# A change to a kernel

A Trainium2 kernel in raw Bass for eight cores. Each change is traced through the code before it is run; then its result is given, and at the end why.

## The inputs

From the reference program:

~~~python
kernel_name = 'mk_seq_postln_d1_jaxref_2048_0b6d9c'
~~~

The reference program's inputs, by name, type and shape, before any split over the cores:

~~~text
L0_attn_x: float32 [4, 2048, 2048]
L0_attn_w_q: float32 [2048, 2048]
L0_attn_w_k: float32 [2048, 2048]
L0_attn_w_v: float32 [2048, 2048]
L0_attn_w_o: float32 [2048, 2048]
L0_attn_gate: float32 [1]
L0_attn_memories: float32 [4, 2048, 2048]
L0_attn_memory_norms: float32 [4, 2048]
L0_ffn_w_up: float32 [4096, 2048]
L0_ffn_w_down: float32 [2048, 4096]
~~~

## The kernel

This version passes the check below. Parts that the changes do not touch are left out, as marked.

~~~python
import math
import numpy as np
import ml_dtypes
from contextlib import ExitStack
import concourse.bass as bass
import concourse.mybir as mybir
from concourse.bass_utils import run_bass_kernel_spmd
F32 = mybir.dt.float32
BF16 = mybir.dt.bfloat16
F8 = mybir.dt.float8e4
ALU = mybir.AluOpType
AX = mybir.AxisListType
AF = mybir.ActivationFunctionType
BF = ml_dtypes.bfloat16
D = 2048
S = 2048
M4 = 4
DI = 4096
NCK = 16
NCI = 32
OWN = 1024
CH = 512
ATT_SCALE = float(128) ** -0.5
LN_EPS = 1e-5
MAGIC = 12582912.0
ATT_EPS = 1e-6
Q_EPS = 1e-5
NB8 = 8
QUNITS = ([(oc, 0) for oc in range(4)] + [(oc, 1) for oc in range(4)]
          + [(oc, lc) for oc in range(4, NCK) for lc in (0, 1)]
          + [(oc, lc) for oc in range(NCK) for lc in (2, 3)])
NQ = len(QUNITS)
NPAIR = 8
NSTEP = 16 * NPAIR
MAG_Q, MAG_KV = 32, 20
def cell_order():
    cells = [("k", 0, n) for n in range(8)] + [("v", 0, n) for n in range(16)]
    for step in range(NSTEP + 2):
        p, t = divmod(step, 16)
        if p < NPAIR - 1:
            cells += [("k", p + 1, t)] if t < 8 else [("v", p + 1, 2 * t - 16), ("v", p + 1, 2 * t - 15)]
        if step % 2 and step >= 3:
            cells.append(("o", (step - 3) // 2, 0))
    return {c: i for i, c in enumerate(cells)}
CELL = cell_order()
NA = 40
def build_program():
    nc = bass.Bass("TRN2", target_bir_lowering=False)
    dt = nc.dram_tensor
# ... lines 50 to 67 left out
    wdn8 = dt("wdn8", [4 * 128, NCI * CH], F8, kind="Internal")
# ... lines 69 to 71 left out
    with root:
        def sem(name):
            return root.enter_context(nc.semaphore(name))
        base = (int(nc.sbuf_base) + 31) // 32 * 32
        def tile(name, parts, cols, dtype, at):
            return nc.alloc_sbuf_tensor_at(name, [parts, cols], dtype, offset=base + at)
        idb = tile("idb", 128, 128, BF16, 212544)
        onerf = tile("onerf", 1, 128, F32, 212000)
        onecf = tile("onecf", 128, 1, F32, 211968)
        gb = tile("gb", 128, 2, F32, 211680)
        wtilb = tile("wtilb", 128, M4, F32, 211648)
        coefb = tile("coefb", 128, 8 * M4, F32, 211520)
        rr = tile("rr", 1, 16, F32, 211456)
        swupb = tile("swupb", 128, 1, F32, 211424)
        swdnb = tile("swdnb", 128, 1, F32, 211392)
        thrup = tile("thrup", 128, 1, F32, 211360)
        thrdn = tile("thrdn", 128, 1, F32, 211328)
        swpart = tile("swpart", 128, 128, F32, 210816)
        swr = tile("swr", 1, 8, F32, 210464)
        mntf = tile("mntf", 128, NCK * M4, F32, 210176)
# ... lines 92 to 112 left out
        pt = [tile("pt0", 128, 16 * 256, BF16, 81920), tile("pt1", 128, 16 * 256, BF16, 90112)]
        pp = [tile("pp%d" % i, 128, S, BF16, 163840 + 4096 * i) for i in range(3)]
        sigT = tile("sigT", 128, NCK * OWN, BF16, 131072)
        scrB1 = tile("scrB1", 128, 2048, F32, 163840)
        scrB2 = tile("scrB2", 128, 2048, F32, 172032)
        membuf = [tile("membuf0", 128, M4 * NCK * 256, BF16, 0),
                  tile("membuf1", 128, M4 * NCK * 256, BF16, 32768)]
        mtok = [tile("mtok0", 128, 8 * 256, BF16, 65536), tile("mtok1", 128, 8 * 256, BF16, 69632)]
        wstA = [tile("wstA0", 128, 2048, F32, 180224), tile("wstA1", 128, 2048, F32, 188416)]
        tnbA = tile("tnbA", 128, 2048, BF16, 196608)
        toutA = [tile("toutA0", 128, 2048, F8, 200704), tile("toutA1", 128, 2048, F8, 202752)]
        wstB = [tile("wstB0", 128, 1024, F32, 114688), tile("wstB1", 128, 1024, F32, 118784)]
        tnbB = tile("tnbB", 128, 1024, BF16, 122880)
        toutB = [tile("toutB0", 128, 1024, F8, 124928), tile("toutB1", 128, 1024, F8, 125952)]
        wos = [tile("wos%d" % i, 128, NCK * CH, BF16, 16384 * i) for i in range(4)]
        yb = [tile("yb0", 128, D, F32, 180224), tile("yb1", 128, D, F32, 188416)]
        mag = tile("mag", 128, D, F32, 196608)
# ... lines 130 to 133 left out
        wdn = [tile("wdn%d" % u, 128, NCI * CH, F8, at) for u, at in enumerate((65536, 81920, 114688, 98304))]
# ... lines 135 to 138 left out
        rqT = [tile("rqT%d" % ss, 128, DI, BF16, 8192 * ss) for ss in range(8)]
        yd = [tile("yd%d" % i, 128, D, F32, 131072 + 8192 * i) for i in range(4)]
        magc = tile("magc", 128, 1, F32, 208896)
        swupb = tile("swupb", 128, 1, F32, 208928)
        swdnb = tile("swdnb", 128, 1, F32, 208960)
        thrup = tile("thrup", 128, 1, F32, 208992)
        thrdn = tile("thrdn", 128, 1, F32, 209024)
        st1 = tile("st1", 128, 48, F32, 209056)
        mv1 = tile("mv1", 128, 16, F32, 209248)
        mv2 = tile("mv2", 128, 16, F32, 209312)
        pm = tile("pm", 128, 16, F32, 209376)
        c8 = [tile("c8_%d" % i, 128, 8, F32, 209440 + 32 * i) for i in range(17)]
        (ve1, sd1, rs1, nb1, mx1, qs1, f1, rm2, hm2, ih2, s2c, hh2, f2, ve2, sd2, rs2, nb2) = c8
        ps_all = root.enter_context(nc.psum_tensor("ps_all", [128, 4096], F32))
        ps = [ps_all[:, i * 512:(i + 1) * 512] for i in range(8)]
        psb_all = ps_all.bitcast(BF16)
        psb = [psb_all[:, i * 1024:(i + 1) * 1024] for i in range(8)]
        v_own, s_own = sem("v_own"), sem("s_own")
        owned = {"v": 0, "s": 0}
        def vset(ins):
            owned["v"] += 1
            ins.then_inc(v_own, 1)
            nc.vector.wait_ge(v_own, owned["v"])
        def sset(ins):
            owned["s"] += 1
            ins.then_inc(s_own, 1)
            nc.scalar.wait_ge(s_own, owned["s"])
# ... lines 166 to 175 left out
        s_mm, mx_v, p_s, n_v, tb_mm, pt_ev = (
            sem(n) for n in ("s_mm", "mx_v", "p_s", "n_v", "tb_mm", "pt_ev"))
        ac_mm, ac_ev = sem("ac_mm"), sem("ac_ev")
        g_sig, g_mm, g_v, sw_red = (sem(n) for n in ("g_sig", "g_mm", "g_v", "sw_red"))
        sg_all = sem("sg_all")
        rel_mm, rel_v, rel_exp, wt_v, wt_mm = (sem(n) for n in ("rel_mm", "rel_v", "rel_exp", "wt_v", "wt_mm"))
        rawt_mm, coef_v = sem("rawt_mm"), sem("coef_v")
        m_mm, m_s, m_v = (sem(n) for n in ("m_mm", "m_s", "m_v"))
        swred_v, swsum_mm, swsc_v, swbc_mm, sw_v = (
            sem(n) for n in ("swred_v", "swsum_mm", "swsc_v", "swbc_mm", "sw_v"))
        t_mm, t_ev = sem("t_mm"), sem("t_ev")
        wa_in, wa_st = [sem("wa_in0"), sem("wa_in1")], [sem("wa_st0"), sem("wa_st1")]
        wb_in, wb_st = [sem("wb_in0"), sem("wb_in1")], [sem("wb_st0"), sem("wb_st1")]
        ta_v, tb_v = sem("ta_v"), sem("tb_v")
        wo_in = [sem("wo_in%d" % i) for i in range(4)]
        wu_in = [sem("wu_in%d" % i) for i in range(8)]
        wd_in = [sem("wd_in%d" % i) for i in range(4)]
# ... lines 193 to 195 left out
        cell_mm, cell_ev = sem("cell_mm"), sem("cell_ev")
# ... lines 197 to 201 left out
        WO, UP, DN = 0, 32, 96
        def bank_of(c):
            return 2 + c % 6
        NB = 2 * (64 - NA)
        def piece(i):
            if i < 32:
                j, c = divmod(i, 4)
                return wup8, wupB, j, c * 2048
            u, c = divmod(i - 32, 8)
            return wdn8, wdnB, u, c * 2048
        def pieces_a(n):
            return max(0, min(NA, NA * (n - 2) // 54))
        def pieces_b(n):
            return min(NB, NB * n // 58)
        areas, last_in, before = [], {0: -1, 1: -1}, []
        for step in range(NSTEP):
            j = step % 8
# ... lines 219 to 223 left out
        def scores(step):
            n = 128 * (step % 8 + 1)
            if len(areas[step]) == 2:
                return ps_all[:, 0:2048].rearrange("p (w c) -> p w c", w=2)[:, :, 0:n]
            a = areas[step][0] * 1024
            return ps_all[:, a:a + 1024].rearrange("p (w c) -> p w c", w=2)[:, :, 0:n]
        pieces_of, piece_end = [], []
        for step in range(NSTEP):
# ... lines 232 to 236 left out
        def pool_program(g):
            def chunk(lc):
                for dq in range(4):
                    g.dma_start(xTb[:, lc * 8192 + dq * 2048: lc * 8192 + (dq + 1) * 2048],
                                xB.ap()[lc * 128:(lc + 1) * 128, dq * 2048:(dq + 1) * 2048]
                                ).then_inc(x_in[lc] if lc else x0_in[dq], 16)
            def query_weights(oc):
                g.dma_start(wq[oc][:], wqB.ap()[oc * 128:(oc + 1) * 128, :]).then_inc(wq_in[oc], 16)
# ... lines 245 to 281 left out
            for ht in range(4):
# ... lines 283 to 285 left out
                                woB.ap()[ht * 128:(ht + 1) * 128, dq * 2048:(dq + 1) * 2048]
                                ).then_inc(wo_in[ht], 16)
                if ht == 1:
                    g.wait_ge(ta_v, NA)
                    for b in range(2):
                        g.dma_start(yb[b][:], x_own.ap()[b * 128:(b + 1) * 128, :]).then_inc(xr_in[b], 16)
            g.wait_ge(wa_st[0], 16 * (NA // 2))
            g.wait_ge(wa_st[1], 16 * (NA // 2))
            for j in range(6):
                if j == 4:
                    g.wait_ge(m_v, 64)
                g.dma_start(wup[j][:], wup8.ap()[j * 128:(j + 1) * 128, :]).then_inc(wu_in[j], 16)
            def keep(b):
                g.wait_ge(x2_s, b + 1)
                g.dma_start(x2d.ap()[b * 128:(b + 1) * 128, :], yb[b % 2][:]).then_inc(x2_st[b % 2], 16)
# ... lines 301 to 307 left out
            for j in (6, 7):
                g.dma_start(wup[j][:], wup8.ap()[j * 128:(j + 1) * 128, :]).then_inc(wu_in[j], 16)
            keep(7)
            g.wait_ge(cell_mm, UP + 32)
            g.dma_start(wdn[0][:], wdn8.ap()[0:128, :]).then_inc(wd_in[0], 16)
            g.wait_ge(wb_st[0], 16 * (48 - NA))
            g.wait_ge(wb_st[1], 16 * (48 - NA))
            g.wait_ge(cell_mm, UP + 48)
            g.dma_start(wdn[1][:, 0:8192], wdn8.ap()[128:256, 0:8192]).then_inc(wd_in[1], 16)
            g.wait_ge(tb_v, NB)
            g.wait_ge(wb_st[0], 16 * (NB // 2))
            g.wait_ge(wb_st[1], 16 * (NB // 2))
            g.dma_start(wdn[2][:], wdn8.ap()[256:384, :]).then_inc(wd_in[2], 16)
            g.wait_ge(cell_mm, DN)
            g.dma_start(wdn[1][:, 8192:16384], wdn8.ap()[128:256, 8192:16384]).then_inc(wd_in[1], 16)
            g.wait_ge(x2_st[0], 64)
            g.wait_ge(x2_st[1], 64)
            g.dma_start(yd[0][:], x2d.ap()[0:128, :]).then_inc(x2_in[0], 16)
            g.dma_start(wdn[3][:], wdn8.ap()[384:512, :]).then_inc(wd_in[3], 16)
            for ss in range(1, 8):
# ... lines 328 to 330 left out
        def sync_program(sy):
# ... lines 332 to 340 left out
            for i in range(128):
# ... lines 342 to 347 left out
                else:
                    rb, chb = divmod(i - 64, 16)
                    part = wdnB.ap()[rb * 128:(rb + 1) * 128, chb * 1024:(chb + 1) * 1024]
                sy.dma_start(swst[buf][:], part).then_inc(sw_in[buf], 16)
            sy.wait_ge(n_v, NSTEP)
            sy.wait_ge(sw_red, 128)
            def fetch_a(i):
                kept, given, row, col = piece(i)
                sy.dma_start(wstA[i % 2][:], given.ap()[row * 128:(row + 1) * 128, col:col + 2048]
                             ).then_inc(wa_in[i % 2], 16)
            fetch_a(0)
            fetch_a(1)
            for i in range(NA):
                kept, given, row, col = piece(i)
                sy.wait_ge(ta_v, i + 1)
                sy.dma_start(kept.ap()[row * 128:(row + 1) * 128, col:col + 2048], toutA[i % 2][:]
                             ).then_inc(wa_st[i % 2], 16)
                if i + 2 < NA:
                    fetch_a(i + 2)
            def fetch_b(i):
                kept, given, row, col = piece(NA + i // 2)
                c0 = col + 1024 * (i % 2)
                sy.dma_start(wstB[i % 2][:], given.ap()[row * 128:(row + 1) * 128, c0:c0 + 1024]
                             ).then_inc(wb_in[i % 2], 16)
            sy.wait_ge(cell_mm, UP)
            fetch_b(0)
            fetch_b(1)
            for i in range(NB):
                kept, given, row, col = piece(NA + i // 2)
                c0 = col + 1024 * (i % 2)
                sy.wait_ge(tb_v, i + 1)
                sy.dma_start(kept.ap()[row * 128:(row + 1) * 128, c0:c0 + 1024], toutB[i % 2][:]
                             ).then_inc(wb_st[i % 2], 16)
                if i + 2 < NB:
                    fetch_b(i + 2)
            for ss in range(8):
                sy.wait_ge(ob_s, ss + 1)
                sy.dma_start(out.ap()[ss * 128:(ss + 1) * 128, :], yd[ss % 4][:]).then_inc(out_st[ss % 4], 16)
            for i in range(4):
                sy.wait_ge(out_st[i], 32)
        def tensor_program(t):
            t.wait_ge(mn_in, 16)
            def raw(n):
                oc, lc = QUNITS[n]
                t.wait_ge(q_ev, n + 1)
                t.matmul(ps[6 + lc][0:M4, 0:CH], mntb[:, oc * M4:(oc + 1) * M4], sig[n % 3][:],
                         start=(oc == 0), stop=(oc == NCK - 1)).then_inc(raw_mm, 1)
# ... lines 395 to 409 left out
            def free_cell(cell):
                i = CELL[cell]
                if i >= 2:
                    t.wait_ge(ac_ev, i - 1)
                return ps[4 + i % 2]
            def keys(p, n):
                hip, st = divmod(n, 4)
                t.wait_ge(k_in, 16 * (p + 1))
                dst = free_cell(("k", p, n))
                for dc in range(NCK):
                    mm = t.matmul(dst[:, 0:CH], kw[:, dc * 256 + hip * 128: dc * 256 + hip * 128 + 128],
                                  xTb[:, st * 8192 + dc * CH: st * 8192 + (dc + 1) * CH],
                                  start=(dc == 0), stop=(dc == NCK - 1))
                mm.then_inc(ac_mm, 1)
            def values(p, kb):
                t.wait_ge(v_in, 16 * (p + 1))
                dst = free_cell(("v", p, kb))
                c0 = (kb // 4) * 8192 + (kb % 4) * 128
                for dc in range(NCK):
                    mm = t.matmul(dst[:, 0:256], xTb[:, c0 + dc * CH: c0 + dc * CH + 128],
                                  vw[:, dc * 256:(dc + 1) * 256], start=(dc == 0), stop=(dc == NCK - 1))
                mm.then_inc(ac_mm, 1)
# ... lines 432 to 473 left out
            def weights_turned(step):
                n = 128 * (step % 8 + 1)
                t.wait_ge(n_v, step + 1)
                for b, s0, s1 in pieces_of[step]:
                    if b >= 2:
                        t.wait_ge(pt_ev, b - 1)
                    for s_ in range(s0, s1):
                        c0 = (s_ % 2) * n + (s_ // 2) * 128
                        mm = t.transpose(psb[6 + b % 2][:, (s_ - s0) * 128:(s_ - s0 + 1) * 128],
                                         pp[step % 3][:, c0:c0 + 128], idb[:])
                    mm.then_inc(tb_mm, 1)
            def outputs(i):
                h, two = divmod(i, 4)
                p = h // 2
                step = 2 * i + 1
                t.wait_ge(pt_ev, piece_end[step])
                dst = free_cell(("o", i, 0))
                blocks = 4 * two + 4
                for s_ in range(blocks):
                    kb = (s_ % 2) * 8 + s_ // 2
                    c0 = 0 if s_ < blocks - 2 else 128
                    mm = t.matmul(dst[:, c0:256], vv[p % 2][:, kb * 256 + (h % 2) * 128: kb * 256 + (h % 2) * 128 + 128],
                                  pt[i % 2][:, s_ * 256 + c0:(s_ + 1) * 256],
                                  start=(s_ == 0), stop=(s_ == blocks - 1))
                mm.then_inc(ac_mm, 1)
# ... lines 499 to 509 left out
                    weights_turned(step - 1)
                if step % 2 and step >= 3:
                    outputs((step - 3) // 2)
            t.wait_ge(pt_ev, piece_end[-1])
            t.wait_ge(swred_v, 1)
            t.matmul(ps[6][0:1, 0:1], pm[:, 0:1], onecf[:, 0:1], start=True, stop=True)
            t.matmul(ps[6][0:1, 1:2], pm[:, 1:2], onecf[:, 0:1], start=True, stop=True).then_inc(swsum_mm, 1)
            t.wait_ge(sig_in, 256)
            t.wait_ge(p_s, NSTEP)
            def turned(oc):
                t.wait_ge(m_v, 8 * (oc // 2 + 1))
                if oc == 0:
                    t.wait_ge(ac_ev, len(CELL))
                if oc >= 2:
                    t.wait_ge(t_ev, oc - 1)
                for ss in range(8):
                    c0 = ss * 256 + (oc % 2) * 128
                    mm = t.transpose(psb[4 + oc % 2][:, ss * 128:(ss + 1) * 128],
                                     mtok[(oc // 2) % 2][:, c0:c0 + 128], idb[:])
                mm.then_inc(t_mm, 1)
            for et in range(8):
                buf = et % 2
                t.wait_ge(mem_in[buf], 64 * (et // 2 + 1))
                for ss in range(8):
# ... lines 534 to 541 left out
                                          membuf[buf][:, (m * NCK + dc) * 256:(m * NCK + dc + 1) * 256],
                                          start=(dc == 0), stop=(dc == NCK - 1))
                    mm.then_inc(m_mm, 1)
                    if n == 1:
                        t.wait_ge(swsc_v, 1)
                        t.matmul(ps[7][:, 0:4], onerf[:, :], swr[0:1, 2:6], start=True, stop=True
                                 ).then_inc(swbc_mm, 1)
                    if et and ss in (2, 5):
                        turned(2 * et - 2 + (ss == 5))
            turned(14)
            turned(15)
            t.wait_ge(t_ev, 16)
            def cell_bank(c):
                if c >= 6:
                    t.wait_ge(cell_ev, c - 5)
                return ps[bank_of(c)]
            def x_turned(ss):
                t.wait_ge(xq_v, ss + 1)
                for h2 in range(2):
                    i = 2 * ss + h2
                    if i >= 2:
                        t.wait_ge(tr_ev, i - 1)
                    for j in range(8):
                        dc = h2 * 8 + j
                        mm = t.transpose(psb[i % 2][:, j * 128:(j + 1) * 128],
                                         xq[:, dc * 128:(dc + 1) * 128], idb[:])
                    mm.then_inc(tr_mm, 1)
# ... lines 569 to 581 left out
            def r_turned(ss, k):
                n = 4 * ss + k
                t.wait_ge(rq_v, n + 1)
                t.wait_ge(tr_ev, 16 + n - 1)
                for j in range(8):
                    mm = t.transpose(psb[n % 2][:, j * 128:(j + 1) * 128],
                                     rq[n % 2][:, j * 128:(j + 1) * 128], idb[:])
                mm.then_inc(tr_mm, 1)
# ... lines 590 to 620 left out
        def scalar_program(s):
# ... lines 622 to 630 left out
            def taken(cell):
                kind, p, n = cell
                i = CELL[cell]
                bank = ps[4 + i % 2]
                if kind == "k":
                    hip, st = divmod(n, 4)
                    dst, given = kT[p % 2][:, hip * S + st * CH: hip * S + (st + 1) * CH], bank[:, 0:CH]
                elif kind == "v":
                    dst, given = vv[p % 2][:, n * 256:(n + 1) * 256], bank[:, 0:256]
                else:
                    h, two = divmod(p, 4)
                    dst, given = lsT[:, h * OWN + two * 256: h * OWN + (two + 1) * 256], bank[:, 0:256]
                s.wait_ge(ac_mm, i + 1)
                s.activation(dst, given, AF.Copy).then_inc(ac_ev, 1)
            def weights_taken(step):
                i, half = divmod(step, 2)
                for b, s0, s1 in pieces_of[step]:
                    s.wait_ge(tb_mm, b + 1)
                    if i >= 2:
                        s.wait_ge(ac_mm, CELL["o", i - 2, 0] + 1)
                    dst = pt[i % 2][:, s0 * 256:s1 * 256].rearrange("p (c w) -> p c w", w=256)
                    s.activation(dst[:, :, half * 128:(half + 1) * 128],
                                 psb[6 + b % 2][:, 0:(s1 - s0) * 128].rearrange("p (c w) -> p c w", w=128), AF.Copy
                                 ).then_inc(pt_ev, 1)
            def rel_weights():
                s.wait_ge(rel_v, 1)
                s.activation(rr[0:1, 9:13], rr[0:1, 5:9], AF.Exp).then_inc(rel_exp, 1)
# ... lines 658 to 663 left out
            for step in range(NSTEP + 3):
# ... lines 665 to 667 left out
                    weights_taken(step - 2)
                if step % 2 == 0 and step >= 4:
                    taken(("o", (step - 4) // 2, 0))
                if more and u >= 8:
                    taken(("v", p + 1, 2 * u - 16))
                if step < NSTEP:
                    n = 128 * (step % 8 + 1)
# ... lines 675 to 695 left out
            def x_taken(ss):
                for h2 in range(2):
                    i = 2 * ss + h2
                    s.wait_ge(tr_mm, i + 1)
                    s.activation(xqT[:, ss * D + h2 * 1024: ss * D + (h2 + 1) * 1024],
                                 psb[i % 2][:, 0:1024], AF.Copy).then_inc(tr_ev, 1)
            s.wait_ge(wa_st[0], 16 * (NA // 2))
            s.wait_ge(wa_st[1], 16 * (NA // 2))
            for b in range(8):
                y = yb[b % 2][:]
                s.wait_ge(l1a_v, b + 1)
# ... lines 707 to 716 left out
            def r_taken(ss, k):
                n = 4 * ss + k
                s.wait_ge(tr_mm, 16 + n + 1)
                s.activation(rqT[ss][:, k * 1024:(k + 1) * 1024], psb[n % 2][:, 0:1024], AF.Copy
                             ).then_inc(tr_ev, 1)
# ... lines 722 to 739 left out
        def vector_program(v):
            def magnitude(i):
                buf = i % 4
                v.wait_ge(sw_in[buf], 16 * (i // 4 + 1))
                v.reduce_sum(swpart[:, i:i + 1], swst[buf][:], AX.X, apply_absolute_value=True
                             ).then_inc(sw_red, 1)
# ... lines 746 to 792 left out
            def divided(step):
                c = step % 4
                n = 128 * (step % 8 + 1)
                v.wait_ge(p_s, step + 1)
                vset(v.reciprocal(rden[:, c:c + 1], den[:, c:c + 1]))
                v.tensor_scalar(pp[step % 3][:, 0:2 * n], pp[step % 3][:, 0:2 * n], rden[:, c:c + 1], gb[:, 1:2],
                                ALU.mult, ALU.mult).then_inc(n_v, 1)
            for step in range(NSTEP):
                c = step % 4
                v.wait_ge(s_mm, step + 1)
                v.tensor_reduce(nmax[:, c:c + 1], scores(step), AX.XY, ALU.max, negate=True).then_inc(mx_v, 1)
                if step:
                    divided(step - 1)
                if mags < 128:
                    magnitude(mags)
                    mags += 1
            divided(NSTEP - 1)
            v.memset(magc[:], MAGIC)
            v.wait_ge(sw_red, 128)
            vset(v.reduce_sum(pm[:, 0:1], swpart[:, 0:64], AX.X))
            v.reduce_sum(pm[:, 1:2], swpart[:, 64:128], AX.X).then_inc(swred_v, 1)
            def gated(oc):
                cols = slice(oc * OWN, (oc + 1) * OWN)
                v.wait_ge(t_mm, oc + 1)
                v.scalar_tensor_tensor(lsT[:, cols], psb[4 + oc % 2][:, 0:1024], gb[:, 0:1], lsT[:, cols],
                                       ALU.mult, ALU.add).then_inc(t_ev, 1)
            def thresholds():
                v.wait_ge(swsum_mm, 1)
                vset(v.tensor_copy(swr[0:1, 0:2], ps[6][0:1, 0:2]))
                vset(v.tensor_scalar(swr[0:1, 2:4], swr[0:1, 0:2], 1.0 / (D * DI), Q_EPS, ALU.mult, ALU.max))
                v.tensor_single_scalar(swr[0:1, 4:6], swr[0:1, 2:4], 0.5, ALU.mult).then_inc(swsc_v, 1)
                v.wait_ge(swbc_mm, 1)
                for dst, j in ((swupb, 0), (swdnb, 1), (thrup, 2)):
                    v.tensor_copy(dst[:], ps[7][:, j:j + 1])
                v.tensor_copy(thrdn[:], ps[7][:, 3:4]).then_inc(sw_v, 1)
                v.wait_ge(sw_v, 1)
            def ternary_a(i):
                thr = thrup if i < 32 else thrdn
                v.wait_ge(wa_in[i % 2], 16 * (i // 2 + 1))
                if i:
                    v.wait_ge(ta_v, i)
                vset(v.tensor_scalar(tnbA[:], wstA[i % 2][:], -1.0, thr[:, 0:1], ALU.mult, ALU.is_gt))
                if i >= 2:
                    v.wait_ge(wa_st[i % 2], 16 * (i // 2))
                v.scalar_tensor_tensor(toutA[i % 2][:], wstA[i % 2][:], thr[:, 0:1], tnbA[:],
                                       ALU.is_gt, ALU.subtract, saturate=False).then_inc(ta_v, 1)
            def ternary_b(i):
                v.wait_ge(wb_in[i % 2], 16 * (i // 2 + 1))
                if i:
                    v.wait_ge(tb_v, i)
                vset(v.tensor_scalar(tnbB[:], wstB[i % 2][:], -1.0, thrdn[:, 0:1], ALU.mult, ALU.is_gt))
                if i >= 2:
                    v.wait_ge(wb_st[i % 2], 16 * (i // 2))
                v.scalar_tensor_tensor(toutB[i % 2][:], wstB[i % 2][:], thrdn[:, 0:1], tnbB[:],
                                       ALU.is_gt, ALU.subtract, saturate=False).then_inc(tb_v, 1)
            for n in range(64):
                et, ss = divmod(n, 8)
                grp, off = 2 * (ss % 2), 512 * (n % 2)
                if n == 1:
                    thresholds()
                v.wait_ge(m_s, n + 1)
                v.scalar_tensor_tensor(scrB2[:, off:off + 256], ps[grp][:, 256:512],
                                       coefb[:, ss * M4 + 1:ss * M4 + 2], scrB1[:, off:off + 256],
# ... lines 856 to 861 left out
                v.tensor_add(mtok[et % 2][:, ss * 256:(ss + 1) * 256],
                             scrB2[:, off:off + 256], scrB2[:, off + 256:off + 512]).then_inc(m_v, 1)
                if et and ss in (3, 6):
                    gated(2 * et - 2 + (ss == 6))
                for i in range(pieces_a(n), pieces_a(n + 1)):
                    ternary_a(i)
            gated(14)
            gated(15)
            def wo_cell(ss, ht):
                c = WO + 4 * ss + ht
                y = yb[ss % 2][:, ht * CH:(ht + 1) * CH]
                if ht == 0:
                    v.wait_ge(xr_in[ss % 2], 16 * (ss // 2 + 1))
                v.wait_ge(cell_mm, c + 1)
                v.tensor_tensor(y, ps[bank_of(c)], y, ALU.add).then_inc(cell_ev, 1)
                v.wait_ge(cell_ev, c + 1)
                s0 = (ss % 2) * 24 + ht * 6
                vset(v.bn_stats(st1[:, s0:s0 + 6], y))
            def ln1_moments(b):
                vset(v.bn_aggr(mv1[:, 2 * b:2 * b + 2], st1[:, (b % 2) * 24:(b % 2) * 24 + 24]))
                v.tensor_single_scalar(ve1[:, b:b + 1], mv1[:, 2 * b + 1:2 * b + 2], LN_EPS, ALU.add
                                       ).then_inc(l1a_v, 1)
            def ln1_scale(b):
                v.wait_ge(l1_s, b + 1)
                vset(v.reciprocal(rs1[:, b:b + 1], sd1[:, b:b + 1]))
                v.tensor_scalar(nb1[:, b:b + 1], mv1[:, 2 * b:2 * b + 1], -1.0, rs1[:, b:b + 1],
                                ALU.mult, ALU.mult).then_inc(l1b_v, 1)
            def x_scale(b):
                v.wait_ge(x2_s, b + 1)
                vset(v.reduce_max(mx1[:, b:b + 1], yb[b % 2][:], AX.X, apply_absolute_value=True))
                vset(v.tensor_single_scalar(mx1[:, b:b + 1], mx1[:, b:b + 1], Q_EPS, ALU.max))
                vset(v.reciprocal(qs1[:, b:b + 1], mx1[:, b:b + 1]))
                v.tensor_single_scalar(qs1[:, b:b + 1], qs1[:, b:b + 1], 127.0, ALU.mult).then_inc(l1c_v, 1)
                vset(v.tensor_scalar(f1[:, b:b + 1], mx1[:, b:b + 1], 1.0 / 127.0, swupb[:, 0:1],
                                     ALU.mult, ALU.mult))
            def x_whole(b):
                v.wait_ge(mag_s, b + 1)
                if b:
                    v.wait_ge(tr_mm, 2 * b)
                v.tensor_single_scalar(xq[:], mag[:], MAGIC, ALU.subtract).then_inc(xq_v, 1)
            def ln1_step(b, ht):
                if ht == 0:
                    ln1_scale(b)
                elif ht == 1:
                    x_scale(b)
                elif ht == 3:
                    x_whole(b)
# ... lines 909 to 914 left out
            def up_cell(ss, j):
                c = UP + 8 * ss + j
                if j == 0 and ss >= 1:
                    v.wait_ge(sq_s, 4 * ss - 4)
                    v.wait_ge(x2_st[0], 64)
                    v.wait_ge(x2_st[1], 64)
                v.wait_ge(cell_mm, c + 1)
                v.tensor_scalar(rbuf[ss][:, j * CH:(j + 1) * CH], ps[bank_of(c)], 0.0, None, ALU.max, ALU.max,
                                accum_out=pm[:, (ss % 2) * 8 + j:(ss % 2) * 8 + j + 1]).then_inc(cell_ev, 1)
            def r_scale(ss):
                one = slice(ss, ss + 1)
                v.wait_ge(cell_ev, UP + 8 * ss + 8)
                vset(v.reduce_max(rm2[:, one], pm[:, (ss % 2) * 8:(ss % 2) * 8 + 8], AX.X))
                vset(v.tensor_scalar(hm2[:, one], rm2[:, one], f1[:, one], math.sqrt(Q_EPS), ALU.mult, ALU.max))
                vset(v.reciprocal(ih2[:, one], hm2[:, one]))
                v.tensor_scalar(s2c[:, one], ih2[:, one], f1[:, one], math.sqrt(127.0), ALU.mult, ALU.mult
                                ).then_inc(s2_v, 1)
                vset(v.tensor_scalar(hh2[:, one], hm2[:, one], hm2[:, one], 1.0 / 127.0, ALU.mult, ALU.mult))
                vset(v.tensor_scalar(f2[:, one], hh2[:, one], swdnb[:, 0:1], None, ALU.mult))
            def r_whole(ss, k):
                n = 4 * ss + k
                v.wait_ge(sq_s, n + 1)
                v.wait_ge(tr_mm, 16 + max(0, n - 1))
                v.tensor_scalar(rq[n % 2][:], sq[n % 2][:], MAGIC, MAGIC, ALU.add, ALU.subtract).then_inc(rq_v, 1)
            for ss in range(8):
                for j in range(8):
                    up_cell(ss, j)
                    if ss == 0 and j < 4:
                        ln1_step(7, j)
                    if ss and 1 <= j <= 4:
                        r_whole(ss - 1, j - 1)
                    n = 8 * ss + j
                    for i in range(pieces_b(n), pieces_b(n + 1)):
                        ternary_b(i)
                r_scale(ss)
            def down_cell(ss, u):
                c = DN + 4 * ss + u
                y = yd[ss % 4][:, u * CH:(u + 1) * CH]
                if u == 0:
                    v.wait_ge(x2_in[ss % 4], 16 * (ss // 4 + 1))
                v.wait_ge(cell_mm, c + 1)
                v.scalar_tensor_tensor(y, ps[bank_of(c)], f2[:, ss:ss + 1], y, ALU.mult, ALU.add
                                       ).then_inc(cell_ev, 1)
                v.wait_ge(cell_ev, c + 1)
                s0 = (ss % 2) * 24 + u * 6
                vset(v.bn_stats(st1[:, s0:s0 + 6], y))
# ... lines 961 to 982 left out
def own_rows(h):
    return np.concatenate([np.arange(b * 128, (b + 1) * 128) for b in range(h, 16, 2)])
def _mask(h):
    p = np.arange(128)
    tri = np.where(p[None, :] <= p[:, None], 0.0, -1e9)
    other = np.full((128, 128), -1e9 if h == 0 else 0.0)
    return np.concatenate([tri, other], axis=1).astype(BF)
_CONSTS = None
def _consts():
    global _CONSTS
    if _CONSTS is None:
        _CONSTS = {
            "identb": np.eye(128, dtype=BF),
            "ident4": np.eye(4, dtype=np.float32),
            "onesrf": np.ones((1, 128), np.float32),
            "onescf": np.ones((128, 1), np.float32),
        }
    return _CONSTS
def _blocked(w, width):
    rows, cols = w.shape
    b = w.reshape(rows // 128, 128, cols // width, width).transpose(2, 1, 0, 3)
    return np.ascontiguousarray(b.reshape(cols // width * 128, rows // 128 * width))
# ... lines 1005 to 1023 left out
    for core in range(8):
# ... lines 1025 to 1033 left out
    for core in range(8):
# ... lines 1035 to 1037 left out
~~~

## The check

Each version is built for the chip and then run in the instruction-level simulator with its race detector on. The run must end, and the outputs must be finite and agree with the reference within bounds. A version can fail by a data race, a semaphore race, a deadlock, NaN or inf, wrong values, a read of memory that it has not written, or a refusal by the build. The simulator fills memory that was never written with NaN and refuses most reads of bytes that still belong to an earlier tile. The race detector takes semaphore waits and drains, with what follows from them, as order. Queue order serves between TensorE's matmuls and transposes, except in the row-tile case below; on another engine it does not order a compute instruction's write after an earlier compute instruction's read, whatever the distance. It also counts as data races, when nothing orders them, two engines on one PSUM bank and 32-partition quadrant, reads included; two matmuls from different row tiles of one tiling mode into one bank and quadrant; and two Pool instructions in which different Q7 cores both read or both write the same 16 partitions, the cores being counted from each operand's start partition. A wait on an engine's compute instruction covers its earlier compute instructions. Most reads of SBUF or PSUM bytes last written under another tensor's name are refused, padding included.

## Change 1, to the kernel above

~~~diff
--- before.py
+++ after.py
@@ -33,6 +33,7 @@
 NPAIR = 8
 NSTEP = 16 * NPAIR
 MAG_Q, MAG_KV = 32, 20
+SUM_STEP, THR_STEP, PIECE_STEP = 41, 43, 46
 def cell_order():
     cells = [("k", 0, n) for n in range(8)] + [("v", 0, n) for n in range(16)]
     for step in range(NSTEP + 2):
@@ -41,9 +42,11 @@
             cells += [("k", p + 1, t)] if t < 8 else [("v", p + 1, 2 * t - 16), ("v", p + 1, 2 * t - 15)]
         if step % 2 and step >= 3:
             cells.append(("o", (step - 3) // 2, 0))
+        if step in (SUM_STEP, THR_STEP):
+            cells.append(("w", step, 0))
     return {c: i for i, c in enumerate(cells)}
 CELL = cell_order()
-NA = 40
+NA, NP = 40, 64
 def build_program():
     nc = bass.Bass("TRN2", target_bir_lowering=False)
     dt = nc.dram_tensor
@@ -82,10 +85,6 @@
         wtilb = tile("wtilb", 128, M4, F32, 211648)
         coefb = tile("coefb", 128, 8 * M4, F32, 211520)
         rr = tile("rr", 1, 16, F32, 211456)
-        swupb = tile("swupb", 128, 1, F32, 211424)
-        swdnb = tile("swdnb", 128, 1, F32, 211392)
-        thrup = tile("thrup", 128, 1, F32, 211360)
-        thrdn = tile("thrdn", 128, 1, F32, 211328)
         swpart = tile("swpart", 128, 128, F32, 210816)
         swr = tile("swr", 1, 8, F32, 210464)
         mntf = tile("mntf", 128, NCK * M4, F32, 210176)
@@ -113,17 +112,14 @@
         pt = [tile("pt0", 128, 16 * 256, BF16, 81920), tile("pt1", 128, 16 * 256, BF16, 90112)]
         pp = [tile("pp%d" % i, 128, S, BF16, 163840 + 4096 * i) for i in range(3)]
         sigT = tile("sigT", 128, NCK * OWN, BF16, 131072)
-        scrB1 = tile("scrB1", 128, 2048, F32, 163840)
-        scrB2 = tile("scrB2", 128, 2048, F32, 172032)
+        scrB1 = tile("scrB1", 128, 1024, F32, 163840)
+        scrB2 = tile("scrB2", 128, 1024, F32, 172032)
         membuf = [tile("membuf0", 128, M4 * NCK * 256, BF16, 0),
                   tile("membuf1", 128, M4 * NCK * 256, BF16, 32768)]
         mtok = [tile("mtok0", 128, 8 * 256, BF16, 65536), tile("mtok1", 128, 8 * 256, BF16, 69632)]
-        wstA = [tile("wstA0", 128, 2048, F32, 180224), tile("wstA1", 128, 2048, F32, 188416)]
-        tnbA = tile("tnbA", 128, 2048, BF16, 196608)
-        toutA = [tile("toutA0", 128, 2048, F8, 200704), tile("toutA1", 128, 2048, F8, 202752)]
-        wstB = [tile("wstB0", 128, 1024, F32, 114688), tile("wstB1", 128, 1024, F32, 118784)]
-        tnbB = tile("tnbB", 128, 1024, BF16, 122880)
-        toutB = [tile("toutB0", 128, 1024, F8, 124928), tile("toutB1", 128, 1024, F8, 125952)]
+        wst = [tile("wst0", 128, 2048, F32, 188416), tile("wst1", 128, 2048, F32, 196608)]
+        tnb = tile("tnb", 128, 2048, BF16, 176128)
+        tout = [tile("tout0", 128, 2048, F8, 180224), tile("tout1", 128, 2048, F8, 182272)]
         wos = [tile("wos%d" % i, 128, NCK * CH, BF16, 16384 * i) for i in range(4)]
         yb = [tile("yb0", 128, D, F32, 180224), tile("yb1", 128, D, F32, 188416)]
         mag = tile("mag", 128, D, F32, 196608)
@@ -139,10 +135,8 @@
         rqT = [tile("rqT%d" % ss, 128, DI, BF16, 8192 * ss) for ss in range(8)]
         yd = [tile("yd%d" % i, 128, D, F32, 131072 + 8192 * i) for i in range(4)]
         magc = tile("magc", 128, 1, F32, 208896)
-        swupb = tile("swupb", 128, 1, F32, 208928)
-        swdnb = tile("swdnb", 128, 1, F32, 208960)
-        thrup = tile("thrup", 128, 1, F32, 208992)
-        thrdn = tile("thrdn", 128, 1, F32, 209024)
+        sw4 = tile("sw4", 128, 4, F32, 208928)
+        swupb, swdnb, thrup, thrdn = (sw4[:, i:i + 1] for i in range(4))
         st1 = tile("st1", 128, 48, F32, 209056)
         mv1 = tile("mv1", 128, 16, F32, 209248)
         mv2 = tile("mv2", 128, 16, F32, 209312)
@@ -181,12 +175,10 @@
         rel_mm, rel_v, rel_exp, wt_v, wt_mm = (sem(n) for n in ("rel_mm", "rel_v", "rel_exp", "wt_v", "wt_mm"))
         rawt_mm, coef_v = sem("rawt_mm"), sem("coef_v")
         m_mm, m_s, m_v = (sem(n) for n in ("m_mm", "m_s", "m_v"))
-        swred_v, swsum_mm, swsc_v, swbc_mm, sw_v = (
-            sem(n) for n in ("swred_v", "swsum_mm", "swsc_v", "swbc_mm", "sw_v"))
+        swred_v, swsc_v = sem("swred_v"), sem("swsc_v")
         t_mm, t_ev = sem("t_mm"), sem("t_ev")
-        wa_in, wa_st = [sem("wa_in0"), sem("wa_in1")], [sem("wa_st0"), sem("wa_st1")]
-        wb_in, wb_st = [sem("wb_in0"), sem("wb_in1")], [sem("wb_st0"), sem("wb_st1")]
-        ta_v, tb_v = sem("ta_v"), sem("tb_v")
+        wt_in, wt_st = [sem("wt_in0"), sem("wt_in1")], [sem("wt_st0"), sem("wt_st1")]
+        th_v = sem("th_v")
         wo_in = [sem("wo_in%d" % i) for i in range(4)]
         wu_in = [sem("wu_in%d" % i) for i in range(8)]
         wd_in = [sem("wd_in%d" % i) for i in range(4)]
@@ -202,17 +194,14 @@
         WO, UP, DN = 0, 32, 96
         def bank_of(c):
             return 2 + c % 6
-        NB = 2 * (64 - NA)
         def piece(i):
             if i < 32:
                 j, c = divmod(i, 4)
                 return wup8, wupB, j, c * 2048
             u, c = divmod(i - 32, 8)
             return wdn8, wdnB, u, c * 2048
-        def pieces_a(n):
-            return max(0, min(NA, NA * (n - 2) // 54))
-        def pieces_b(n):
-            return min(NB, NB * n // 58)
+        def pieces_m(n):
+            return NA + max(0, min(NP - NA, (NP - NA) * (n - 2) // 50))
         areas, last_in, before = [], {0: -1, 1: -1}, []
         for step in range(NSTEP):
             j = step % 8
@@ -286,11 +275,11 @@
                                 woB.ap()[ht * 128:(ht + 1) * 128, dq * 2048:(dq + 1) * 2048]
                                 ).then_inc(wo_in[ht], 16)
                 if ht == 1:
-                    g.wait_ge(ta_v, NA)
+                    g.wait_ge(th_v, NP)
+                    g.wait_ge(wt_st[0], 16 * (NP // 2))
+                    g.wait_ge(wt_st[1], 16 * (NP // 2))
                     for b in range(2):
                         g.dma_start(yb[b][:], x_own.ap()[b * 128:(b + 1) * 128, :]).then_inc(xr_in[b], 16)
-            g.wait_ge(wa_st[0], 16 * (NA // 2))
-            g.wait_ge(wa_st[1], 16 * (NA // 2))
             for j in range(6):
                 if j == 4:
                     g.wait_ge(m_v, 64)
@@ -310,14 +299,9 @@
             keep(7)
             g.wait_ge(cell_mm, UP + 32)
             g.dma_start(wdn[0][:], wdn8.ap()[0:128, :]).then_inc(wd_in[0], 16)
-            g.wait_ge(wb_st[0], 16 * (48 - NA))
-            g.wait_ge(wb_st[1], 16 * (48 - NA))
+            g.dma_start(wdn[2][:], wdn8.ap()[256:384, :]).then_inc(wd_in[2], 16)
             g.wait_ge(cell_mm, UP + 48)
             g.dma_start(wdn[1][:, 0:8192], wdn8.ap()[128:256, 0:8192]).then_inc(wd_in[1], 16)
-            g.wait_ge(tb_v, NB)
-            g.wait_ge(wb_st[0], 16 * (NB // 2))
-            g.wait_ge(wb_st[1], 16 * (NB // 2))
-            g.dma_start(wdn[2][:], wdn8.ap()[256:384, :]).then_inc(wd_in[2], 16)
             g.wait_ge(cell_mm, DN)
             g.dma_start(wdn[1][:, 8192:16384], wdn8.ap()[128:256, 8192:16384]).then_inc(wd_in[1], 16)
             g.wait_ge(x2_st[0], 64)
@@ -349,37 +333,20 @@
                     rb, chb = divmod(i - 64, 16)
                     part = wdnB.ap()[rb * 128:(rb + 1) * 128, chb * 1024:(chb + 1) * 1024]
                 sy.dma_start(swst[buf][:], part).then_inc(sw_in[buf], 16)
-            sy.wait_ge(n_v, NSTEP)
             sy.wait_ge(sw_red, 128)
-            def fetch_a(i):
+            def fetch(i):
                 kept, given, row, col = piece(i)
-                sy.dma_start(wstA[i % 2][:], given.ap()[row * 128:(row + 1) * 128, col:col + 2048]
-                             ).then_inc(wa_in[i % 2], 16)
-            fetch_a(0)
-            fetch_a(1)
-            for i in range(NA):
+                sy.dma_start(wst[i % 2][:], given.ap()[row * 128:(row + 1) * 128, col:col + 2048]
+                             ).then_inc(wt_in[i % 2], 16)
+            fetch(0)
+            fetch(1)
+            for i in range(NP):
                 kept, given, row, col = piece(i)
-                sy.wait_ge(ta_v, i + 1)
-                sy.dma_start(kept.ap()[row * 128:(row + 1) * 128, col:col + 2048], toutA[i % 2][:]
-                             ).then_inc(wa_st[i % 2], 16)
-                if i + 2 < NA:
-                    fetch_a(i + 2)
-            def fetch_b(i):
-                kept, given, row, col = piece(NA + i // 2)
-                c0 = col + 1024 * (i % 2)
-                sy.dma_start(wstB[i % 2][:], given.ap()[row * 128:(row + 1) * 128, c0:c0 + 1024]
-                             ).then_inc(wb_in[i % 2], 16)
-            sy.wait_ge(cell_mm, UP)
-            fetch_b(0)
-            fetch_b(1)
-            for i in range(NB):
-                kept, given, row, col = piece(NA + i // 2)
-                c0 = col + 1024 * (i % 2)
-                sy.wait_ge(tb_v, i + 1)
-                sy.dma_start(kept.ap()[row * 128:(row + 1) * 128, c0:c0 + 1024], toutB[i % 2][:]
-                             ).then_inc(wb_st[i % 2], 16)
-                if i + 2 < NB:
-                    fetch_b(i + 2)
+                sy.wait_ge(th_v, i + 1)
+                sy.dma_start(kept.ap()[row * 128:(row + 1) * 128, col:col + 2048], tout[i % 2][:]
+                             ).then_inc(wt_st[i % 2], 16)
+                if i + 2 < NP:
+                    fetch(i + 2)
             for ss in range(8):
                 sy.wait_ge(ob_s, ss + 1)
                 sy.dma_start(out.ap()[ss * 128:(ss + 1) * 128, :], yd[ss % 4][:]).then_inc(out_st[ss % 4], 16)
@@ -510,10 +477,15 @@
                     weights_turned(step - 1)
                 if step % 2 and step >= 3:
                     outputs((step - 3) // 2)
-            t.wait_ge(pt_ev, piece_end[-1])
-            t.wait_ge(swred_v, 1)
-            t.matmul(ps[6][0:1, 0:1], pm[:, 0:1], onecf[:, 0:1], start=True, stop=True)
-            t.matmul(ps[6][0:1, 1:2], pm[:, 1:2], onecf[:, 0:1], start=True, stop=True).then_inc(swsum_mm, 1)
+                if step == SUM_STEP:
+                    t.wait_ge(swred_v, 1)
+                    dst = free_cell(("w", step, 0))
+                    t.matmul(dst[0:1, 0:1], pm[:, 0:1], onecf[:, 0:1], start=True, stop=True)
+                    t.matmul(dst[0:1, 1:2], pm[:, 1:2], onecf[:, 0:1], start=True, stop=True).then_inc(ac_mm, 1)
+                if step == THR_STEP:
+                    t.wait_ge(swsc_v, 1)
+                    dst = free_cell(("w", step, 0))
+                    t.matmul(dst[:, 0:4], onerf[:, :], swr[0:1, 2:6], start=True, stop=True).then_inc(ac_mm, 1)
             t.wait_ge(sig_in, 256)
             t.wait_ge(p_s, NSTEP)
             def turned(oc):
@@ -542,10 +514,6 @@
                                           membuf[buf][:, (m * NCK + dc) * 256:(m * NCK + dc + 1) * 256],
                                           start=(dc == 0), stop=(dc == NCK - 1))
                     mm.then_inc(m_mm, 1)
-                    if n == 1:
-                        t.wait_ge(swsc_v, 1)
-                        t.matmul(ps[7][:, 0:4], onerf[:, :], swr[0:1, 2:6], start=True, stop=True
-                                 ).then_inc(swbc_mm, 1)
                     if et and ss in (2, 5):
                         turned(2 * et - 2 + (ss == 5))
             turned(14)
@@ -637,9 +605,11 @@
                     dst, given = kT[p % 2][:, hip * S + st * CH: hip * S + (st + 1) * CH], bank[:, 0:CH]
                 elif kind == "v":
                     dst, given = vv[p % 2][:, n * 256:(n + 1) * 256], bank[:, 0:256]
-                else:
+                elif kind == "o":
                     h, two = divmod(p, 4)
                     dst, given = lsT[:, h * OWN + two * 256: h * OWN + (two + 1) * 256], bank[:, 0:256]
+                if kind == "w":
+                    dst, given = (swr[0:1, 0:2], bank[0:1, 0:2]) if p == SUM_STEP else (sw4[:, 0:4], bank[:, 0:4])
                 s.wait_ge(ac_mm, i + 1)
                 s.activation(dst, given, AF.Copy).then_inc(ac_ev, 1)
             def weights_taken(step):
@@ -668,6 +638,8 @@
                     weights_taken(step - 2)
                 if step % 2 == 0 and step >= 4:
                     taken(("o", (step - 4) // 2, 0))
+                if step - 1 in (SUM_STEP, THR_STEP):
+                    taken(("w", step - 1, 0))
                 if more and u >= 8:
                     taken(("v", p + 1, 2 * u - 16))
                 if step < NSTEP:
@@ -699,8 +671,7 @@
                     s.wait_ge(tr_mm, i + 1)
                     s.activation(xqT[:, ss * D + h2 * 1024: ss * D + (h2 + 1) * 1024],
                                  psb[i % 2][:, 0:1024], AF.Copy).then_inc(tr_ev, 1)
-            s.wait_ge(wa_st[0], 16 * (NA // 2))
-            s.wait_ge(wa_st[1], 16 * (NA // 2))
+            s.wait_ge(th_v, NP)
             for b in range(8):
                 y = yb[b % 2][:]
                 s.wait_ge(l1a_v, b + 1)
@@ -797,59 +768,60 @@
                 vset(v.reciprocal(rden[:, c:c + 1], den[:, c:c + 1]))
                 v.tensor_scalar(pp[step % 3][:, 0:2 * n], pp[step % 3][:, 0:2 * n], rden[:, c:c + 1], gb[:, 1:2],
                                 ALU.mult, ALU.mult).then_inc(n_v, 1)
+            def mean_parts():
+                v.wait_ge(sw_red, 128)
+                vset(v.reduce_sum(pm[:, 0:1], swpart[:, 0:64], AX.X))
+                v.reduce_sum(pm[:, 1:2], swpart[:, 64:128], AX.X).then_inc(swred_v, 1)
+            def thresholds():
+                v.wait_ge(ac_ev, CELL["w", SUM_STEP, 0] + 1)
+                vset(v.tensor_scalar(swr[0:1, 2:4], swr[0:1, 0:2], 1.0 / (D * DI), Q_EPS, ALU.mult, ALU.max))
+                v.tensor_single_scalar(swr[0:1, 4:6], swr[0:1, 2:4], 0.5, ALU.mult).then_inc(swsc_v, 1)
+            def ternary_half(n):
+                i, second = divmod(n, 2)
+                thr = thrup if i < 32 else thrdn
+                if not second:
+                    v.wait_ge(wt_in[i % 2], 16 * (i // 2 + 1))
+                    if i:
+                        v.wait_ge(th_v, i)
+                    vset(v.tensor_scalar(tnb[:], wst[i % 2][:], -1.0, thr, ALU.mult, ALU.is_gt))
+                else:
+                    if i >= 2:
+                        v.wait_ge(wt_st[i % 2], 16 * (i // 2))
+                    v.scalar_tensor_tensor(tout[i % 2][:], wst[i % 2][:], thr, tnb[:],
+                                           ALU.is_gt, ALU.subtract, saturate=False).then_inc(th_v, 1)
+            halves = 0
             for step in range(NSTEP):
                 c = step % 4
                 v.wait_ge(s_mm, step + 1)
                 v.tensor_reduce(nmax[:, c:c + 1], scores(step), AX.XY, ALU.max, negate=True).then_inc(mx_v, 1)
                 if step:
                     divided(step - 1)
-                if mags < 128:
+                for _ in range(min(2, 128 - mags)):
                     magnitude(mags)
                     mags += 1
+                if step == SUM_STEP - 1:
+                    mean_parts()
+                if step == SUM_STEP + 1:
+                    thresholds()
+                if step == PIECE_STEP - 1:
+                    v.wait_ge(ac_ev, CELL["w", THR_STEP, 0] + 1)
+                if step >= PIECE_STEP and halves < 2 * NA:
+                    ternary_half(halves)
+                    halves += 1
             divided(NSTEP - 1)
+            while halves < 2 * NA:
+                ternary_half(halves)
+                halves += 1
             v.memset(magc[:], MAGIC)
-            v.wait_ge(sw_red, 128)
-            vset(v.reduce_sum(pm[:, 0:1], swpart[:, 0:64], AX.X))
-            v.reduce_sum(pm[:, 1:2], swpart[:, 64:128], AX.X).then_inc(swred_v, 1)
+            v.wait_ge(coef_v, 8)
             def gated(oc):
                 cols = slice(oc * OWN, (oc + 1) * OWN)
                 v.wait_ge(t_mm, oc + 1)
                 v.scalar_tensor_tensor(lsT[:, cols], psb[4 + oc % 2][:, 0:1024], gb[:, 0:1], lsT[:, cols],
                                        ALU.mult, ALU.add).then_inc(t_ev, 1)
-            def thresholds():
-                v.wait_ge(swsum_mm, 1)
-                vset(v.tensor_copy(swr[0:1, 0:2], ps[6][0:1, 0:2]))
-                vset(v.tensor_scalar(swr[0:1, 2:4], swr[0:1, 0:2], 1.0 / (D * DI), Q_EPS, ALU.mult, ALU.max))
-                v.tensor_single_scalar(swr[0:1, 4:6], swr[0:1, 2:4], 0.5, ALU.mult).then_inc(swsc_v, 1)
-                v.wait_ge(swbc_mm, 1)
-                for dst, j in ((swupb, 0), (swdnb, 1), (thrup, 2)):
-                    v.tensor_copy(dst[:], ps[7][:, j:j + 1])
-                v.tensor_copy(thrdn[:], ps[7][:, 3:4]).then_inc(sw_v, 1)
-                v.wait_ge(sw_v, 1)
-            def ternary_a(i):
-                thr = thrup if i < 32 else thrdn
-                v.wait_ge(wa_in[i % 2], 16 * (i // 2 + 1))
-                if i:
-                    v.wait_ge(ta_v, i)
-                vset(v.tensor_scalar(tnbA[:], wstA[i % 2][:], -1.0, thr[:, 0:1], ALU.mult, ALU.is_gt))
-                if i >= 2:
-                    v.wait_ge(wa_st[i % 2], 16 * (i // 2))
-                v.scalar_tensor_tensor(toutA[i % 2][:], wstA[i % 2][:], thr[:, 0:1], tnbA[:],
-                                       ALU.is_gt, ALU.subtract, saturate=False).then_inc(ta_v, 1)
-            def ternary_b(i):
-                v.wait_ge(wb_in[i % 2], 16 * (i // 2 + 1))
-                if i:
-                    v.wait_ge(tb_v, i)
-                vset(v.tensor_scalar(tnbB[:], wstB[i % 2][:], -1.0, thrdn[:, 0:1], ALU.mult, ALU.is_gt))
-                if i >= 2:
-                    v.wait_ge(wb_st[i % 2], 16 * (i // 2))
-                v.scalar_tensor_tensor(toutB[i % 2][:], wstB[i % 2][:], thrdn[:, 0:1], tnbB[:],
-                                       ALU.is_gt, ALU.subtract, saturate=False).then_inc(tb_v, 1)
             for n in range(64):
                 et, ss = divmod(n, 8)
                 grp, off = 2 * (ss % 2), 512 * (n % 2)
-                if n == 1:
-                    thresholds()
                 v.wait_ge(m_s, n + 1)
                 v.scalar_tensor_tensor(scrB2[:, off:off + 256], ps[grp][:, 256:512],
                                        coefb[:, ss * M4 + 1:ss * M4 + 2], scrB1[:, off:off + 256],
@@ -863,8 +835,9 @@
                              scrB2[:, off:off + 256], scrB2[:, off + 256:off + 512]).then_inc(m_v, 1)
                 if et and ss in (3, 6):
                     gated(2 * et - 2 + (ss == 6))
-                for i in range(pieces_a(n), pieces_a(n + 1)):
-                    ternary_a(i)
+                for i in range(pieces_m(n), pieces_m(n + 1)):
+                    ternary_half(2 * i)
+                    ternary_half(2 * i + 1)
             gated(14)
             gated(15)
             def wo_cell(ss, ht):
@@ -892,7 +865,7 @@
                 vset(v.tensor_single_scalar(mx1[:, b:b + 1], mx1[:, b:b + 1], Q_EPS, ALU.max))
                 vset(v.reciprocal(qs1[:, b:b + 1], mx1[:, b:b + 1]))
                 v.tensor_single_scalar(qs1[:, b:b + 1], qs1[:, b:b + 1], 127.0, ALU.mult).then_inc(l1c_v, 1)
-                vset(v.tensor_scalar(f1[:, b:b + 1], mx1[:, b:b + 1], 1.0 / 127.0, swupb[:, 0:1],
+                vset(v.tensor_scalar(f1[:, b:b + 1], mx1[:, b:b + 1], 1.0 / 127.0, swupb,
                                      ALU.mult, ALU.mult))
             def x_whole(b):
                 v.wait_ge(mag_s, b + 1)
@@ -930,7 +903,7 @@
                 v.tensor_scalar(s2c[:, one], ih2[:, one], f1[:, one], math.sqrt(127.0), ALU.mult, ALU.mult
                                 ).then_inc(s2_v, 1)
                 vset(v.tensor_scalar(hh2[:, one], hm2[:, one], hm2[:, one], 1.0 / 127.0, ALU.mult, ALU.mult))
-                vset(v.tensor_scalar(f2[:, one], hh2[:, one], swdnb[:, 0:1], None, ALU.mult))
+                vset(v.tensor_scalar(f2[:, one], hh2[:, one], swdnb, None, ALU.mult))
             def r_whole(ss, k):
                 n = 4 * ss + k
                 v.wait_ge(sq_s, n + 1)
@@ -943,9 +916,6 @@
                         ln1_step(7, j)
                     if ss and 1 <= j <= 4:
                         r_whole(ss - 1, j - 1)
-                    n = 8 * ss + j
-                    for i in range(pieces_b(n), pieces_b(n + 1)):
-                        ternary_b(i)
                 r_scale(ss)
             def down_cell(ss, u):
                 c = DN + 4 * ss + u
~~~

### Trace

1. Hunks in order.
 - Constants: `SUM_STEP, THR_STEP, PIECE_STEP = 41, 43, 46`, `NP = 64`; `cell_order` gains two "w" cells.
 - Tiles: the early swupb..thrdn go; `sw4` at 208928; `scrB1`/`scrB2` cut to 1024 columns; wstA/tnbA/toutA/wstB/tnbB/toutB become `wst` (188416, 196608), `tnb` (176128), `tout` (180224, 182272).
 - Semaphores: `swsum_mm`, `swbc_mm`, `sw_v`, `wa_*`, `wb_*`, `ta_v`, `tb_v` become `wt_in`, `wt_st`, `th_v`, with ac_mm/ac_ev for the sums.
 - Pool: the yb loads wait for all 64 pieces; `wdn[2]` moves to `UP + 32`.
 - Sync: the `n_v` wait goes; one loop of 64 pieces.
 - Tensor: the three small matmuls move to bank 4 in steps 41 and 43; the last pt_ev wait goes.
 - Scalar: takes the "w" cells; waits `th_v` before LN1.
 - Vector: two magnitudes a step, sums, thresholds and half pieces inside attention; a `coef_v` wait; 24 pieces in the memory loop, none in the up loop.

2. Cell order. Step 41 has t = 9, so CELL lists v2, v3, o19, w41; step 42 lists v4, v5. Scalar at step 42 runs `taken(("o", 19, 0))`, then `taken(("w", 41, 0))`, then `taken(("v", p + 1, 2 * u - 16))`. Does v4 follow w41? With u = 10 it does, and counting ac_ev by CELL index requires that u (its definition is left out). Step 43 gives o20, w43, and scalar step 44 takes them in that order. Tensor issues w after `outputs` in the same step, which agrees.

3. Bank use. `free_cell` waits `ac_ev >= i - 1`, so cell i-2 in the same bank has been evacuated. The matmuls write `dst[0:1, 0:2]` and `dst[:, 0:4]`; scalar waits `ac_mm >= i + 1`, incremented once per "w" cell, and reads. VectorE no longer touches this bank. `turned` waits `len(CELL)`, which includes both. No collision opens.

4. Deadlock around 40 to 45. The starting `mags` is left out; `MAG_Q, MAG_KV = 32, 20` suggest 52. Then 76 remain, two a step, steps 0 to 37; `mean_parts` at step 40 waits `sw_red >= 128`, already issued. Tensor step 41 waits `swred_v` from vector step 40. Vector step 42 waits ac_ev for w41 after having issued max(42) and divided(41); scalar step 42 needs weights_turned(40), which needs n_v 41 from vector step 41. Tensor step 43 waits `swsc_v` from vector step 42, and vector step 45 waits for w43, taken at scalar step 44. Each wait points backwards, so the chain drains.

5. Values. `swr[0:1, 0:2]` comes from ScalarE Copy; vector makes 2:4 (means) and 4:6 (halves). The broadcast of `swr[0:1, 2:6]` gives sw4 = mean up, mean down, half up, half down, and `swupb, swdnb, thrup, thrdn` name columns 0 to 3 in that order. The first multiplication is held by vset before the second reads. Vector's wait at step 45 covers every later sw4 read. `pm[:, 0:2]` is rewritten only in `up_cell`, long after the ac_ev wait that shows the sums were finished.

6. Half pieces. Steps 46 to 125 hold 80 halves, so pieces 0 to 39 finish inside the loop; the while loop runs zero times. Piece 0: `wt_in[0] >= 16`, tnb under vset, tout0, th_v 1. Piece 1 waits th_v 1 before overwriting tnb. Piece 2 waits `wt_in[0] >= 32` and `wt_st[0] >= 16`, the store of piece 0. fetch(2) follows `th_v >= 1`, so wst0 has been read. Each parity has one load and one store in flight per semaphore, as the Trainium skill's DMA page asks when it says an intermediate count proves nothing. Piece 63: `wt_in[1] >= 512`, `wt_st[1] >= 496`; both agree.

7. Memory loop. `pieces_m(0)` is 40; 24 * (n - 2) // 50 reaches 24 at argument 52, so n = 51 finishes piece 63. Pieces 40 to 63 map to wdn8 rows u = 1..3, with columns of 2048. Could Pool's `th_v >= NP` at ht == 1 block something needed before n = 51? By then wos0 and wos1, which lie over membuf0, are already being loaded, so its final tile et = 6 must be near its end; the loop's own waits are left out. Membuf1's last fill must precede wos, too. No cycle appears.

8. Overlays after the pieces. tnb is 176128..180224, just past scrB2's new end (172032 + 4096). scrB offsets reach 512 + 512 = 1024, inside the tile. yb0 covers tout, yb1 covers wst0; Pool waits th_v 64 and both wt_st 512 before loading. mag covers wst1; ScalarE's `s.wait_ge(th_v, NP)` closes both VectorE's reads and the landed load. wup and wdn loads come after those wt_st waits, so DRAM is complete.

9. `wdn[2]` at UP + 32. It covers 114688..131072. The old wstB/toutB used 114688..126976 from cell_mm UP, so those bytes were free then. The last 4096 bytes were earlier loaded only after UP + 48. Their owner is left out; lsT, 32768 bytes, fits 98304..131072 and is dead at UP. Plausibly free, though not printed.

10. Removed pt_ev wait. Banks 6 and 7 are next written by wo cells, after `t_ev >= 16`. That rests on m_v and m_s, and on ac_ev `len(CELL)`, whose last cell ScalarE takes after its last `weights_taken`. A wait on an engine's compute instruction covers its earlier compute instructions, so those reads are ordered. Banks 0 to 3 keep `t.wait_ge(p_s, NSTEP)`.

11. Removed n_v wait. wst loads now land at 188416..204800 about step 38, and vector writes 176128..184320 from step 46. Does attention still hold anything there? Printed pp ends at 176128. The four swst buffers, 1024 F32 columns each, total exactly 16384 bytes, the size of wst, and the kept wait is `sw_red >= 128`, which is exactly their release. Their addresses, and those of kw, vw, kT and vv, are left out, so this place stays partly open.

12. Other names. `coef_v >= 8` matches eight coefb groups, though its increments are left out. `magc` is covered by later vector increments before ScalarE uses it. wst reads are of bytes written as wst, sw4 of bytes written as sw4. fp32 outputs from ScalarE are legal in SBUF, and the thresholds are [128,1] scalars as before. onecf is read earlier than before; its load wait is left out.

13. Weighing. No printed line yields a fault. The riskiest access is the early load into wst, closed by `sy.wait_ge(sw_red, 128)` if swst lay there; the next is tnb/tout at step 46 over unseen tenants. If something breaks, a race or stale-tile read there is the likely form. The forecast is a pass.

Verdict before the run: it passes the check (chance of passing: 77 in 100).

### Result

The version passed the check. It also gave the right result on a Trainium2 chip.

## Why change 1 passed

A near version failed with a data race:

~~~text
RaceCondition: Single-core race (core 0)
READ(swr_51) without proper synchronization with prior op WRITE(swr_51) which is Activation instruction #338, but this READ is only synchronized with Activation instructions through #335.
Prior Instruction I-17054 : ACT Activation out=[dt.float32@swr_51_set:[[8, 1], [1, 2]]] in=[dt.float32@ps_all_set+2048:[[4096, 1], [1, 2]], 0, 1, 0] func=ActivationFunctionType.Copy  update:S[ac_ev]++1
[cut]
~~~

From that version to this one:

~~~diff
--- before.py
+++ after.py
@@ -176,5 +176,5 @@
         rawt_mm, coef_v = sem("rawt_mm"), sem("coef_v")
         m_mm, m_s, m_v = (sem(n) for n in ("m_mm", "m_s", "m_v"))
-        swred_v, swsc_v, sw_s = sem("swred_v"), sem("swsc_v"), sem("sw_s")
+        swred_v, swsc_v = sem("swred_v"), sem("swsc_v")
         t_mm, t_ev = sem("t_mm"), sem("t_ev")
         wt_in, wt_st = [sem("wt_in0"), sem("wt_in1")], [sem("wt_st0"), sem("wt_st1")]
@@ -641,5 +641,4 @@
                 if step - 1 in (SUM_STEP, THR_STEP):
                     taken(("w", step - 1, 0))
-                    s.nop().then_inc(sw_s, 1)
                 if more and u >= 8:
                     taken(("v", p + 1, 2 * u - 16))
@@ -775,5 +774,5 @@
                 v.reduce_sum(pm[:, 1:2], swpart[:, 64:128], AX.X).then_inc(swred_v, 1)
             def thresholds():
-                v.wait_ge(sw_s, 1)
+                v.wait_ge(ac_ev, CELL["w", SUM_STEP, 0] + 1)
                 vset(v.tensor_scalar(swr[0:1, 2:4], swr[0:1, 0:2], 1.0 / (D * DI), Q_EPS, ALU.mult, ALU.max))
                 v.tensor_single_scalar(swr[0:1, 4:6], swr[0:1, 2:4], 0.5, ALU.mult).then_inc(swsc_v, 1)
@@ -806,5 +805,5 @@
                     thresholds()
                 if step == PIECE_STEP - 1:
-                    v.wait_ge(sw_s, 2)
+                    v.wait_ge(ac_ev, CELL["w", THR_STEP, 0] + 1)
                 if step >= PIECE_STEP and halves < 2 * NA:
                     ternary_half(halves)
~~~

The risk is the new handoff of the sums from ScalarE to VectorE. `taken(("w", 41, 0))` copies bank 4 into `swr[0:1, 0:2]` and increments `ac_ev` on the `s.activation` itself. By hand w41 is cell 104, so `thresholds()` waits for `ac_ev` 105; w43 is cell 110, so the wait before the pieces is for 111. That count stands only once the cell's own Copy is complete, provided the left-out taking order follows CELL, which the pass bears out.

The near version waited on `sw_s`, incremented by `s.nop().then_inc(sw_s, 1)` after the Copy. The message names that Copy: Activation #338, source `ps_all_set+2048` (bank 4), output `swr_51`, update `ac_ev`. The read had order only through #335. The Trainium skill's PSUM page gives the rule: a nop runs on the sequencer, which waits for earlier instructions to be dispatched, not completed, so its increment is no completion signal. The reader is likely the first `tensor_scalar` in `thresholds()`; the message does not name it. The `sw4` wait had the same weakness, and no race there is shown. Before change 1 VectorE made the `swr` copy itself, under `vset`. The near version on a chip: not run.

The trace in hindsight. The forecast was right. Steps 4 and 5 decided it: they order the sums and thresholds by `ac_ev`, but never ask which instruction carries the increment, the point the near version got wrong.

Step 3 is false at "VectorE no longer touches this bank": `gated` still reads `psb[4 + oc % 2]`, banks 4 and 5, and the old sums were in `ps[6]` and `ps[7]`.

Steps 2, 4, 7, 9, 10, 11 and 12 rested on left-out lines: u, the start of `mags`, the mem loads, the place of `lsT`, what else uses banks 6 and 7, the `swst` addresses, the increments of `coef_v`, the load wait of `onecf`. The pass settles in the simulator the early loads into `wst`, the writes to `tnb` and `tout`, and `wdn[2]`.

To carry over. When a small result moves to another engine, check that the semaphore the reader waits on is incremented by the producing instruction itself or by a later compute instruction of its engine, and that its count is that increment's place in the order; an increment on a trailing nop does not show completion unless its engine has first waited for the producing instruction or drained.
